# A change to a kernel

A Trainium2 kernel in raw Bass. Each change is traced through the code before it is run; then its result is given, and at the end why.

## The inputs

From the reference program:

~~~python
kernel_name = 'mk_adj_preln_d4_adj_r2_d4a346'
~~~

The reference program's inputs, by name, type and shape:

~~~text
x: float32 [4096, 128]
adj: float32 [4096, 4096]
L0_gnn_weight: float32 [128, 128]
L0_gnn_bias: float32 [128]
L1_gnn_weight: float32 [256, 128]
L2_gnn_W: float32 [128, 128]
L3_gnn_W1: float32 [128, 128]
L3_gnn_b1: float32 [128]
L3_gnn_W2: float32 [128, 128]
L3_gnn_b2: float32 [128]
~~~

## The kernel

This version passes the check below. Parts that the changes do not touch are left out, as marked.

~~~python
import numpy as np
import concourse.bass as bass
from concourse import mybir
from contextlib import ExitStack
F32, BF16, F8, I32, U32 = (mybir.dt.float32, mybir.dt.bfloat16, mybir.dt.float8e4, mybir.dt.int32,
                           mybir.dt.uint32)
F32R = mybir.dt.float32r
ALU = mybir.AluOpType
ACT = mybir.ActivationFunctionType
AX = mybir.AxisListType.X
ts, ds = bass.ts, bass.ds
P = 128
G = 4
# ... lines 14 to 19 left out
TOP = 4
LIST = 16
MAIN = 5
# ... lines 23 to 36 left out
def program(nc, x, adj, w0, b0, w1, w2, w31, b31, w32, b32, out):
    N, F = x.shape
    NT = N // P
    NG = NT // G
    FE = F + 1
# ... lines 42 to 44 left out
    with ctx:
        def sb(name, shape, dt):
            return ctx.enter_context(nc.sbuf_tensor(name, shape, dt))
        def sem(name):
            return ctx.enter_context(nc.semaphore(name))
# ... lines 50 to 56 stand in the diff
        ring3 = sb("adj_ring", [P, RING - 1, G, G * P], F32R)
        sb("ring_end", [P, (NT * FW * 2 - (RING - 1) * G * G * P * 4) // 4], F32)
        partsA = spare[:, :].rearrange("p (t w) -> p t w", t=NT)
        partsB = sb("partsB", [P, NT, FW], BF16)
        side = sb("side", [P, NT, F], F32)
        with ExitStack() as shared:
            rows = shared.enter_context(nc.sbuf_tensor("rows", [P, 2, N], F32))
        over_sel = rows[:, 0, 0:NT * P // 2].bitcast(BF16).rearrange("p (t s) -> p t s", t=NT)
        over_rows = rows[:, 1, :].rearrange("p (t f) -> p t f", t=NT)
        halves = sb("layer_halves", [P, NT, 2, F], F32R)
        rec = (side[:, :, :].rearrange("p t f -> p (t f)")[:, 0:NT * (OVER + 1)].bitcast(BF16)
               .rearrange("p (t k w) -> p t k w", t=NT, k=2))
        panel = sb("panel", [P, G, NT, P], F8)
        first = sb("first", [P, 2, NT, P], F8)
        wide = sb("wide", [P, NT, F], F32)
        zT = wide[:, :, :].rearrange("p t f -> p (t f)")
# ... lines 73 to 79 stand in the diff
                gath[:, 1, 2 * MAIN + FIRSTS + 1:3 * MAIN + FIRSTS + 1, :]]
        running = gath[:, 0, MAIN:MAIN + FIRSTS, :].rearrange("p (a q) f -> p a (q f)", a=2)
        firsts_all = gath[:, 1, MAIN:MAIN + G, :].rearrange("p q f -> p (q f)")
        ring1 = sb("adj_ring_last", [P, G, G * P], F32R)
        wideT = sb("product_turned", [P, 2, G * P], F32)
        sb("gath_end", [P, 2 * (LIST + 8) * F - (G + 2) * G * P], F32)
        gsc = sb("gsc", [P, G, FE], F32)
        rem = sb("rem", [P, G, FE], F32)
        agg = sb("agg", [P, G, FE], F32)
        xg = sb("xg", [P, G, F], F32)
        hn = sb("hn", [P, G, F], F32)
        hT = sb("hT", [P, G * P], F32)
# ... lines 92 to 96 left out
        W = {k: sb(k, [P, F], F32) for k in ("W0", "W1a", "W1b", "W2", "W31", "W32")}
# ... lines 98 to 112 left out
        rest = sb("rest", [P, NT * 7], F32)
        rest2 = sb("rest2", [P, NT * 7], F32)
# ... lines 115 to 117 left out
        IDX = sb("IDX", [P, NT, LIST], I32)
# ... lines 119 to 153 left out
        d2, d2c, dist, simil = (sb(k, [P, G, TOP], F32) for k in ("d2", "d2_floored", "dist", "simil"))
        ssum, sdeg, sstd, sinv = (sb(k, [P, G], F32) for k in ("sim_sum", "second_degree", "second_std", "second_inv"))
        at = 4 * P + 4 * G * F
        TI, S = (spare[:, at + k * 2 * NT * TOP:at + (k + 1) * 2 * NT * TOP].bitcast(dt)
                     .rearrange("p (t k) -> p t k", k=TOP) for k, dt in ((0, I32), (1, F32)))
        at += 6 * NT * TOP
        top_v, top_i = (spare[:, at + k * 16 * G:at + (k + 1) * 16 * G].bitcast(dt)
                        .rearrange("p (q k) -> p q k", k=8) for k, dt in ((0, F32), (1, U32)))
        zs = spare[:, 0:4 * P].bitcast(F32).rearrange("p (r c) -> p r c", r=2)
        fin = spare[:, 4 * P:4 * P + 4 * G * F].bitcast(F32).rearrange("p (r q f) -> p r q f", r=2, q=G)
        D2INV = sb("D2INV", [P, NT], F32)
# ... lines 165 to 171 stand in the diff
        psT, psW = bank[6], bank[7]
        pool_bank = [bank[0], bank[1], bank[4], bank[5]]
        psV = psT
        tri_bank = [bank[2], bank[3]]
# ... lines 176 to 178 left out
        sq_junk = bank[4][:, :].rearrange("p (q f) -> p q f", q=G)
# ... lines 180 to 187 left out
        s_x = sem("x_group_ready")
# ... lines 189 to 196 left out
        s_side = sem("side_ready")
        s_gsc = sem("operand_ready")
# ... lines 199 to 212 left out
        s_sum = sem("layer_product_taken")
# ... lines 214 to 228 left out
        s_gen_used = sem("general_chunk_used")
        s_gen = sem("general_chain")
        s_load = [sem(f"panel_loaded{i}") for i in range(G)]
        s_tri = sem("first_codes_in_psum")
        s_first = sem("first_chunk_ready")
        s_fp = sem("first_features_in_psum")
# ... lines 235 to 241 stand in the diff
        s_firsts_all = sem("firsts_of_group_ready")
        s_turned = sem("firsts_turned")
        s_max_post = sem("overflow_joined")
# ... lines 245 to 282 left out
        s_keyused = sem("key_row_used")
        s_top = sem("top_chain")
        s_topi = sem("top_lists_ready")
# ... lines 286 to 293 left out
        s_g2 = sem("last_features_stored")
        s_fin = sem("output_ready")
        s_out = [sem(f"output_stored{i}") for i in range(2)]
        s_last = sem("last_chain")
        waited = {k: sem(f"{k}_has_waited") for k in ("pe", "act", "dve", "pool")}
        block = ctx.enter_context(nc.Block())
        class Count:
            def __init__(self, base):
                self.base, self.k = base, 0
            def up(self):
                self.k += 1
                return self.base + self.k
# ... lines 306 to 337 left out
        def grp(t, g):
            return t[:, ds(g * G, G)]
        def turns(eng, body, first=0):
            body(first, True)
            with eng.Fori(first + 1, NG) as g:
                body(g, False)
        @block.sync
        def _(sp):
# ... lines 346 to 368 left out
            def turn(g, peeled):
                for q in range(G):
                    load_rows(g, q, peeled)
                    if not (peeled and q == 0):
                        if q:
                            store_panel(g, q - 1)
                        else:
                            store_panel(g - 1, G - 1)
# ... lines 377 to 394 left out
            with sp.If(short > 0):
                with sp.Fori(0, NT) as t:
                    with sp.Fori(0, N // 64) as c:
                        m = t * (N // 64) + c
                        sp.wait_ge(s_gen_used, m + 1)
                        sp.dma_start(general_mask[:, :], adj[ts(t, P), ts(c, 64)]).then_inc(s_gen_m, 16)
# ... lines 401 to 403 left out
            def load_overflow(g):
                sp.wait_ge(s_over_stored, 16 * (g + 1))
# ... lines 406 to 408 left out
            with sp.Fori(1, NG) as g:
                for c in range(NG):
                    sp.wait_ge(s_tri, NT * (g - 1) + BPB * (c + 1))
                    load_piece(g, c)
                load_overflow(g - 1)
            for ps in range(1, 4):
                if ps == 3:
                    for c in range(NG):
                        sp.wait_ge(s_lprod, (2 * NG - 1) * G + c // 2 + 1)
                        load_piece(0, c)
                    for g, c in FIRST_PAIR:
                        wait_widened(sp, g, c)
                        load_piece(g + 1, c) if g == 0 else load_piece(2, c)
                    with sp.Fori(3, NG) as g:
                        for c in range(NG):
                            wait_widened(sp, g - 1, c)
                            load_piece(g, c)
                def turn(g, peeled):
                    for q in range(G):
                        if peeled and ps == 1:
                            sp.wait_ge(s_tri, NT * (NG - 1) + 2 * BPB * (q + 1))
                        elif peeled and ps == 3:
                            wait_widened(sp, NG - 1, 2 * q)
                            wait_widened(sp, NG - 1, 2 * q + 1)
                        else:
                            sp.wait_ge(s_lprod, (g + (ps - 1) * NG) * G + q - G + 1)
# ... lines 435 to 441 stand in the diff
            pe.wait_ge(s_const, 8)
            pe.wait_ge(s_w0, 16)
            def aux_transposes(s, g, to=psT):
                pe.wait_ge(s_norm, g + s * NG + 1)
                if s:
                    pe.wait_ge(s_side, 1 + (g if s == 1 else NG if s == 2 else g + NG))
                for q in range(G):
                    i = pe.transpose(to[:, q * P:(q + 1) * P], hn[:, q, :], ident[:, :])
                i.then_inc(s_hTp, 1)
            def aux_products(s, g, to=(psW, psV)):
                pe.wait_ge(s_hT, g + s * NG + 1)
                pe.wait_ge(s_gsc, g + SPLIT_OF_PREP[s] * NG + 1)
# ... lines 454 to 475 left out
            def product_chunk(g, q, c, wait_parts):
                t = g * G + q
                if wait_parts:
                    pe.wait_ge(s_parts, c + 1)
                    if c == 3:
                        pe.wait_ge(s_gsc, NG + 1)
# ... lines 482 to 496 left out
            def turn(g, peeled):
                for q in range(1 if peeled else 0, G):
                    before = (g, q - 1) if q else (g - 1, G - 1)
                    for c in range(NT // BPB):
                        if c % 2 == 0:
                            transposes(g, q, c // 2)
                        product_chunk(*before, c, peeled and q == 1)
# ... lines 504 to 590 left out
            def product(u, g, q, ps, j0=0, j1=NT):
                if j0 == 0:
                    pe.wait_ge(s_load[q], 16 * (g + (ps - 1) * NG + 1))
                    pe.wait_ge(s_sum, (g + (ps - 1) * NG) * G + q + 1)
                    pe.sem_inc(waited["pe"], 1)
                i = blocks(u, q, j0, j1)
                if j1 == NT:
                    i.then_inc(s_lprod, 1)
# ... lines 599 to 686 left out
            pe.wait_ge(s_sum, 2 * NT + 4)
# ... lines 688 to 693 left out
            def keys(g, first_tile=False):
                for q in range(G):
                    t = g * G + q
                    pe.wait_ge(s_zs, t + 1)
                    for c in range(8):
# ... lines 699 to 706 left out
                        o = bank[c]
                        pe.matmul(o[:, :], zs[:, q % 2, :], zT[:, c * 512:(c + 1) * 512], start=True, stop=False)
                        pe.matmul(o[:, :], ones3[:, :], SQT[:, c * 512:(c + 1) * 512], start=False, stop=True
                                  ).then_inc(s_key, 1)
            keys(0, True)
            with pe.Fori(1, NG) as g:
# ... lines 713 to 721 stand in the diff
            for s, k in ((s_panel, 2), (s_first, 2), (s_side, 1), (s_keyrow, 8), (s_main_clear, G)):
                act.sem_inc(s, k)
            def std_of(s, g):
# ... lines 725 to 727 left out
            def hT_of(s, g, of=psT):
                act.wait_ge(s_hTp, g + s * NG + 1)
                act.activation(hT[:, :], of[:, :], ACT.Relu).then_inc(s_hT, 1)
            def side_of(s, g, of=psV):
                act.wait_ge(s_hw, g + s * NG + 1)
                act.copy(grp(side, g), of[:, :].rearrange("p (q f) -> p q f", q=G)).then_inc(s_side, 1)
            def part0(u, g):
                act.wait_ge(s_gsc, g + u * NG + 2)
                act.copy(part(u, g, 0), gsc[:, :, :]).then_inc(s_p0, 1)
# ... lines 737 to 739 left out
            def split(u, g):
                part0(u, g)
                part1(u, g)
# ... lines 743 to 748 left out
            def evac_chunk(t, q, c):
                act.wait_ge(s_tr, 4 * t + c + 1)
                act.sem_inc(waited["act"], 1)
# ... lines 752 to 778 left out
            def turn(g, peeled):
                for q in range(G):
                    if not (peeled and q == 0):
                        evac_panel(g, q, peeled)
                    if q == 1 and not peeled:
                        feat_store(g - 1)
                        part0(1, g - 1)
                    if q == 3 and not peeled:
                        part1(1, g - 1)
# ... lines 788 to 866 left out
            def turn(g, peeled):
                if not peeled:
                    after(3, 2, g - 1, ball_in)
                std_of(2, g)
# ... lines 871 to 888 left out
            def take_wide(g, r, first_pair=False):
                if not first_pair:
# ... lines 891 to 896 stand in the diff
            def turn(g, peeled):
                if not peeled:
# ... lines 899 to 904 stand in the diff
            with act.Fori(1, NG - 1) as g:
                turn(g, False)
            widen(0, 0, True)
            widen(0, 2, True)
            widen(0, 3, True)
# ... lines 910 to 915 stand in the diff
            ball_ln(NG - 1)
            widen(1, 2)
# ... lines 918 to 921 left out
            widen(1, 6)
            hT_of(3, NG - 1)
# ... lines 924 to 929 stand in the diff
            take_wide(1, 1, True)
            def z_out(g):
                act.wait_ge(s_zTp, g + 1)
                act.copy(zT[:, ds(g * G * P, G * P)], psT[:, :]).then_inc(s_zT, 1)
                act.wait_ge(s_sqTp, g + 1)
                act.copy(SQT[0:3, ds(g * G * P, G * P)], psW[0:3, :].bitcast(BF16)[:, 0:G * P]).then_inc(s_sqT, 1)
            def wide_turn(g, r, second=False, last=False):
# ... lines 937 to 953 left out
            wide_turn(NG - 1, 1, last=True)
# ... lines 955 to 959 left out
                act.activation(simil[:, :, :], dist[:, :, :], ACT.Exp, scale=-0.5).then_inc(s_exp, 1)
            def second_std(g):
# ... lines 962 to 970 stand in the diff
            def turn(g, peeled, second_group=False, last=False):
                for q in range(G):
                    t = g * G + q
                    if not (last and q == G - 1):
                        if not (peeled and q == 0):
                            act.wait_ge(s_key, 8 * t)
                        act.copy(zs[:, (q + 1) % 2, :], zT[:, ts(t + 1, P)]).then_inc(s_zs, 1)
                    act.wait_ge(s_keyused, t + 1)
                    for c in range(8):
                        if peeled and q == 0 and c == 6:
                            z_out(NG - 1)
                        act.wait_ge(s_key, 8 * t + c + 1)
                        act.copy(rows[:, q % 2, c * 512:(c + 1) * 512], bank[c][:, :]).then_inc(s_keyrow, 1)
                    if not peeled:
                        if q == 1:
                            similarities(g - 1)
                            if not second_group:
                                last_operand(g - 2)
                        if q == 2 and not second_group:
                            part1(5, g - 2)
                        if q == (2 if last else 3):
                            second_std(g - 1)
# ... lines 993 to 1003 left out
            act.wait_ge(s_g2, 16 * NG)
            with act.Fori(0, NG // 2) as h:
                for r in range(2):
                    g = h * 2 + r
                    act.wait_ge(s_fin, g + 1)
                    act.dma_start(out[ds(g * G * P, G * P), :].rearrange("(t p) f -> p t f", p=P),
                                 fin[:, r, :, :]).then_inc(s_out[r], 16)
            for r in range(2):
                act.wait_ge(s_out[r], 16 * (NG // 2))
        @block.gpsimd
        def _(pool):
            pool.iota(blank[:, :], pattern=[[0, LIST * P // BLANKS], [P, BLANKS // P]], base=0,
                      channel_multiplier=1, allow_small_or_imprecise_dtypes=True).then_inc(s_const, 1)
            pool.memset(ident[:, :], 0.0).then_inc(s_const, 1)
            pool.wait_ge(s_const, 2)
            pool.affine_select(out=ident[:, :], in_=ident[:, :], compare_op=ALU.not_equal, fill=1.0, base=0,
                               pattern=[[-1, P]], channel_multiplier=1).then_inc(s_const, 1)
            pool.iota(code_row[:, :], pattern=[[-1, P]], base=P, channel_multiplier=0,
                      allow_small_or_imprecise_dtypes=True)
            pool.iota(block_code[:, :, :], pattern=[[-P, NT], [0, 7]], base=N - P, channel_multiplier=0,
                      allow_small_or_imprecise_dtypes=True)
# ... lines 1025 to 1030 stand in the diff
            pool.memset(upto[:, :], 16.0).then_inc(s_upto, 1)
            pool.memset(eps_ln[:, :], LN_EPS)
            pool.memset(eps_dist[:, :], DISTANCE_EPS)
            pool.memset(ones_col[:, :], 1.0)
            pool.memset(ones3[:, :], 1.0)
            pool.memset(gsc[:, :, F:FE], 1.0).then_inc(s_const, 1)
# ... lines 1037 to 1039 left out
            pool.affine_select(out=tri[:, :], in_=ident[:, :], compare_op=ALU.is_ge, fill=-1.0, base=0,
                               pattern=[[-1, P]], channel_multiplier=1).then_inc(s_const, 1)
            pool.affine_select(out=ones3[:, :], in_=ones3[:, :], compare_op=ALU.is_ge, fill=0.0, base=2,
                               pattern=[[0, P]], channel_multiplier=-1).then_inc(s_const, 1)
            pool.sem_inc(s_rem, 1)
            pool.sem_inc(s_found1, 1)
            def remainder(u, g):
                pool.wait_ge(s_p0, g + u * NG + 1)
                pool.tensor_tensor(rem[:, :, :], gsc[:, :, :], part(u, g, 0), ALU.subtract).then_inc(s_rem, 1)
            def part2(u, g):
                m = g + THIRD[u] * NG
                pool.wait_ge(s_p1, m + 1)
                pool.tensor_tensor(part(u, g, 2), rem[:, :, :], part(u, g, 1), ALU.subtract).then_inc(s_parts, 1)
                pool.wait_ge(s_parts, m + 1)
            def split(u, g):
                remainder(u, g)
                part2(u, g)
            pool.wait_ge(s_upto, 1)
            pool.affine_select(out=upto[:, :], in_=upto[:, :], compare_op=ALU.is_ge, fill=0.0, base=0,
                               pattern=[[1, NG]], channel_multiplier=-1).then_inc(s_upto, 1)
# ... lines 1060 to 1129 left out
            def turn(g, peeled):
                if not peeled:
                    pool.wait_ge(s_counted, 3 * g)
                for q in range(G):
                    count_lists(g, q, peeled)
                    if q == 0 and not peeled:
                        own_rows(g - 1)
                        remainder(1, g - 1)
                    if q == 2 and not peeled:
                        part2(1, g - 1)
                pool.tensor_scalar(blank_now[:, :, :], listed[:, :, :], 0.0, None, ALU.is_equal
                                   ).then_inc(s_list_idx, 1)
                pool.wait_ge(s_list_idx, ISTEPS_OF_LIST * g + 1)
                pool.tensor_tensor(blank_now[:, :, :], blank_now[:, :, :],
                                   blank[:, :].unsqueeze(1).to_broadcast([P, G, LIST]), ALU.mult
                                   ).then_inc(s_list_idx, 1)
                pool.wait_ge(s_list_idx, ISTEPS_OF_LIST * g + 2)
                pool.tensor_tensor(blank_now[:, :, :], blank_now[:, :, :], listed[:, :, :], ALU.subtract
                                   ).then_inc(s_list_idx, 1)
                pool.wait_ge(s_list_idx, ISTEPS_OF_LIST * g + 3)
                pool.sem_inc(waited["pool"], 1)
                pool.tensor_scalar(list_idx[:, :, :], blank_now[:, :, :], 1.0, float(N), ALU.mult, ALU.add
                                   ).then_inc(s_list_idx, 1)
# ... lines 1153 to 1190 left out
            def store_overflow(g):
                pool.wait_ge(s_over_max, g + 1)
                pool.sem_inc(waited["pool"], 1)
                pool.indirect_dma_start(over_dram, bass.IndirectOffsetOnAxis(over_now[:, OVER:OVER + 1], axis=0),
                                        over_max, None).then_inc(s_over_stored, 16)
            def turn(g, peeled):
                for q in range(G):
                    gathers(g, q)
                    if q == 1:
                        rows_landed(g, q)
                        overflow_gathers(g)
                    if q == 3:
                        store_overflow(g)
# ... lines 1204 to 1208 left out
            def low(u, g):
                pool.wait_ge(s_p0, g + u * NG + 1)
                pool.tensor_tensor(halves[:, ds(g * G, G), 1, :], gsc[:, :, 0:F],
                                   halves[:, ds(g * G, G), 0, :].bitcast(F32), ALU.subtract).then_inc(s_rem, 1)
# ... lines 1213 to 1215 left out
            with pool.Fori(0, NG - 2) as g:
# ... lines 1217 to 1222 left out
            widen(0, 6)
            low(4, NG - 1)
            widen(1, 7)
# ... lines 1226 to 1272 stand in the diff
            def bias3(k):
                return B[k][:, :].unsqueeze(1).to_broadcast([P, G, F])
            def normalise(s, g):
                n = g + s * NG
                dve.wait_ge(s_x, n + 1)
                for q in range(G):
                    i = dve.bn_stats(st[:, q, :], xg[:, q, :])
                i.then_inc(s_stats, 1)
                dve.wait_ge(s_stats, n + 1)
                dve.sem_inc(waited["dve"], 1)
# ... lines 1283 to 1294 left out
            def operand(s, g, of=psW):
# ... lines 1296 to 1298 left out
                ps = of[:, :].rearrange("p (q f) -> p q f", q=G)
                if s == 3:
                    dve.tensor_tensor(gsc[:, :, 0:F], ps, per_row(grp(DINV, g)), ALU.mult).then_inc(s_gsc, 1)
                else:
                    dve.tensor_copy(gsc[:, :, 0:F], ps).then_inc(s_gsc, 1)
            def first_stats(g, r):
# ... lines 1305 to 1308 left out
                dve.sem_inc(waited["dve"], 1)
# ... lines 1310 to 1344 left out
            def take_product(u, T, q):
                dve.wait_ge(s_lprod, T + 1)
                w = WIDTH[u]
                dve.tensor_reduce(agg[:, q, 0:w], bank[q][:, 0:3 * w].rearrange("p (k f) -> p f k", k=3),
                                  axis=AX, op=ALU.add).then_inc(s_sum, 1)
# ... lines 1350 to 1380 left out
            def lists(g, q, peeled, second):
                t = g * G + q
                before = (g, q - 1) if q else (0 if second else g - 1, G - 1)
# ... lines 1384 to 1408 left out
                dve.tensor_reduce(agg[:, q, :], bank[q % 2][:, 0:FW].rearrange("p (k f) -> p f k", k=3),
                                  axis=AX, op=ALU.add).then_inc(s_agg, 1)
# ... lines 1411 to 1418 left out
            def turn(g, peeled, second=False):
                for q in range(G):
                    lists(g, q, peeled, second)
# ... lines 1422 to 1620 left out
            def remainder(g):
                dve.wait_ge(s_p0, g + 2 * NG + 1)
                dve.tensor_tensor(rem[:, :, :], gsc[:, :, :], part(2, g, 0), ALU.subtract).then_inc(s_rem, 1)
            def part2(g):
                dve.wait_ge(s_p1, g + 2 * NG + 1)
                dve.tensor_tensor(part(2, g, 2), rem[:, :, :], part(2, g, 1), ALU.subtract).then_inc(s_parts, 1)
            def turn(g, peeled, second=False, last=False):
                before = 0 if second else g - 1
# ... lines 1629 to 1741 left out
            def turn(g, peeled):
                for q in range(G):
                    take_product(2, g * G + q, q)
                if not peeled:
                    operand_ball(g - 1)
                c = Count(5 * NG + g * 2)
                dve.wait_ge(s_sum, (g + 1) * G + 4)
                dve.wait_ge(s_side, g + 2)
                dve.tensor_tensor(tmp[:, :, :], agg[:, :, 0:F], grp(side, g), ALU.add).then_inc(s_post, 1)
                dve.wait_ge(s_post, c.up())
                dve.tensor_tensor(xg[:, :, :], grp(X, g), tmp[:, :, :], ALU.add).then_inc(s_x, 1)
                dve.tensor_tensor(grp(X, g), grp(X, g), tmp[:, :, :], ALU.add).then_inc(s_post, 1)
                dve.wait_ge(s_post, c.up())
                normalise(2, g)
                dve.wait_ge(s_norm, g + 2 * NG + 1)
                half_square(g)
# ... lines 1758 to 1804 left out
            def turn(g, peeled):
                for q in range(G):
                    take_product(3, (g + NG) * G + q, q)
                if not peeled:
                    operand(3, g - 1)
                dve.wait_ge(s_sum, (g + NG + 1) * G + 4)
                ball_out(g)
                c = Count(7 * NG + g)
                dve.tensor_tensor(xg[:, :, :], grp(X, g), tmp[:, :, :], ALU.add).then_inc(s_x, 1)
                dve.tensor_tensor(grp(X, g), grp(X, g), tmp[:, :, :], ALU.add).then_inc(s_post, 1)
                dve.wait_ge(s_post, c.up())
                normalise(3, g)
            turns(dve, turn)
            operand(3, NG - 1)
            def turn(g, r, peeled=False):
# ... lines 1820 to 1824 left out
                dve.tensor_tensor(tmp[:, :, :], bank[2 + r][:, :].rearrange("p (q f) -> p q f", q=G),
                                  per_row(grp(DINV, g)), ALU.mult).then_inc(s_post, 1)
                dve.wait_ge(s_post, c.up())
                dve.sem_inc(s_back_used, 1)
                dve.tensor_tensor(tmp[:, :, :], tmp[:, :, :], bias3("b31"), ALU.add).then_inc(s_post, 1)
                dve.wait_ge(s_post, c.up())
                dve.scalar_tensor_tensor(xg[:, :, :], tmp[:, :, :], SLOPE, tmp[:, :, :], ALU.mult, ALU.max).then_inc(s_z, 1)
# ... lines 1832 to 1836 left out
                dve.tensor_copy(grp(SQ, g), sqg[:, :]).then_inc(s_post, 1)
# ... lines 1838 to 1842 left out
                dve.tensor_tensor(sqr[:, :], sqh[:, :], sqp[:, :, 0], ALU.subtract).then_inc(s_post, 1)
# ... lines 1844 to 1846 left out
                dve.tensor_tensor(sqp[:, :, 2], sqr[:, :], sqp[:, :, 1], ALU.subtract).then_inc(s_post, 1)
                dve.wait_ge(s_post, c.up())
                assert c.k == 12
                dve.sem_inc(s_sqp, 1)
            turn(0, 0, True)
            turn(1, 1)
# ... lines 1853 to 1862 stand in the diff
                dve.tensor_copy(grp(S, g), simil[:, :, :]).then_inc(s_w, 1)
                dve.tensor_reduce(ssum[:, :], simil[:, :, :], axis=AX, op=ALU.add).then_inc(s_w, 1)
            def second_degree(g):
                dve.wait_ge(s_w, 2 * (g + 1))
                dve.tensor_tensor(sdeg[:, :], ssum[:, :], grp(DEG, g), ALU.add).then_inc(s_sdeg, 1)
# ... lines 1868 to 1879 stand in the diff
                for q in range(G):
                    t = g * G + q
                    dve.wait_ge(s_keyrow, 8 * (t + 1) + 8)
                    if q == 0 and not first_group:
                        dve.wait_ge(s_topi, 2 * before + 1)
                    dve.sem_inc(waited["dve"], 1)
                    dve.max(top_v[:, q, :], rows[:, q % 2, :]).then_inc(s_top, 1)
                    if not first_group:
                        if q == 0:
                            distances(before)
                        if q == 1:
                            take_similarities(before)
                        if q == 3:
                            second_inverse(before)
                    dve.wait_ge(s_top, t + 1)
# ... lines 1895 to 1907 stand in the diff
                turn(g, False)
            def top_values(q):
                t = NT - G + q
                dve.wait_ge(s_keyrow, 8 * (t + 1) + 8)
                dve.max(top_v[:, q, :], rows[:, q % 2, :]).then_inc(s_top, 1)
            def top_indices(q):
                t = NT - G + q
                dve.wait_ge(s_top, t + 1)
                dve.max_index(top_i[:, q, :], top_v[:, q, :], rows[:, q % 2, :]).then_inc(s_keyused, 1)
            dve.wait_ge(s_topi, 2 * (NG - 2) + 1)
# ... lines 1918 to 1929 left out
            dve.scalar_tensor_tensor(d2[:, :, :], top_v[:, :, 0:TOP], -2.0, per_row(grp(SQ, NG - 1), TOP),
                                     ALU.mult, ALU.add).then_inc(s_topi, 1)
            dve.wait_ge(s_topi, 2 * NG - 1)
# ... lines 1933 to 1936 left out
            second_inverse(NG - 1)
            scaled_rows(NG - 1)
# ... lines 1939 to 1977 stand in the diff
    import concourse.bacc as bacc
    from concourse.bass_utils import run_bass_kernel_spmd as run
    nc = bacc.Bacc("TRN2", target_bir_lowering=False, num_devices=1)
    arrays, args = {}, []
    for name in _INS:
        a = np.ascontiguousarray(inputs[name])
        arrays[f"in_{name}"] = a
        args.append(nc.dram_tensor(f"in_{name}", a.shape, mybir.dt.from_np(a.dtype), kind="ExternalInput").ap())
    out = nc.dram_tensor("out_x", inputs['x'].shape, F32, kind="ExternalOutput").ap()
    program(nc, *args, out)
    return run(nc, [arrays], core_ids=[0]).results[0]["out_x"]
~~~

## The check

Each version is built for the chip and then run in the instruction-level simulator with its race detector on. The run must end, and the outputs must be finite and agree with the reference within bounds. A version can fail by a data race, a semaphore race, a deadlock, NaN or inf, wrong values, a read of memory that it has not written, or a refusal by the build. The simulator fills memory that was never written with NaN and refuses most reads of bytes that still belong to an earlier tile.

## Change 1, to the kernel above

~~~diff
--- before.py
+++ after.py
@@ -50,7 +50,8 @@
         adjT_dram = nc.dram_tensor("adjT_panels", (NT, P, NT * P // 2), BF16).ap()
         feat_dram = nc.dram_tensor("pool_features", (N + BLANKS, F), F32).ap()
         over_dram = nc.dram_tensor("overflow_maxima", (N + BLANKS, F), F32).ap()
-        g2_dram = nc.dram_tensor("last_features", (N, F), F32).ap()
+        side_dram = nc.dram_tensor("last_rows", (N, F), F32).ap()
+        column_dram = nc.dram_tensor("nearest_columns", (NG, P, G * TOP), BF16).ap()
         X = sb("X", [P, NT, F], F32)
         with ExitStack() as shared:
             spare = shared.enter_context(nc.sbuf_tensor("partsA", [P, NT * FW], BF16))
@@ -73,7 +74,9 @@
         with ExitStack() as shared:
             gath = shared.enter_context(nc.sbuf_tensor("gath", [P, 2, LIST + 8, F], F32))
         over_gath = gath[:, 0, MAIN + FIRSTS:MAIN + FIRSTS + OVER, :]
-        near = [gath[:, i // G, (i % G) * TOP:(i % G + 1) * TOP, :] for i in range(2 * G)]
+        near_a = gath[:, :, :, :].rearrange("p a s f -> p (a s) f")
+        near_b = spare[:, 4096:4096 + 4 * G * TOP * F].bitcast(F32).rearrange("p (s f) -> p s f", f=F)
+        EARLY_GROUPS = 6
         over_max = gath[:, 1, MAIN + FIRSTS, :]
         main = [gath[:, 0, 0:MAIN, :], gath[:, 1, 0:MAIN, :],
                 gath[:, 1, MAIN + FIRSTS + 1:2 * MAIN + FIRSTS + 1, :],
@@ -165,7 +168,28 @@
         own_code = D2INV
         first_mv = [mv, d2[:, :, 0:nc.vector.BN_AGGR_DIM]]
         first_std = [std, v[0]]
+        at += 32 * G
+        top_now = spare[:, at - 16 * G:at].bitcast(I32).rearrange("p (q k) -> p q k", k=8)
+        NK = G * TOP
+        near_col = spare[:, at:at + 2 * NK].bitcast(F32)
+        near_and = spare[:, at + 2 * NK:at + 4 * NK].bitcast(I32).rearrange("p (q k) -> p q k", k=TOP)
+        near_lo = spare[:, at + 4 * NK:at + (4 + NG) * NK].rearrange("p (g c) -> p g c", g=NG)
+        lo_all = [rows[:, 0, r * NK * 64:(r + 1) * NK * 64].bitcast(BF16) for r in range(2)]
+        col_hot = [rows[:, 0, (r + 2) * NK * 64:(r + 3) * NK * 64].bitcast(BF16) for r in range(2)]
+        tile_ge = rows[:, 1, 0:NK * (NT + 1)].rearrange("p (c b) -> p c b", b=NT + 1)
+        tile_hot = [rows[:, 1, (r + 1) * 1024:(r + 1) * 1024 + NK * NT].rearrange("p (c b) -> p c b", b=NT)
+                    for r in range(2)]
+        looked = rows[:, 1, 3072:3072 + TOP * 3 * NT].rearrange("p (c k b) -> p c k b", c=TOP, k=3)
+        d2_rest = rest[:, 0:NT]
+        d2_parts = rest2[:, 0:3 * NT // 2].bitcast(BF16).rearrange("p (k b) -> p k b", k=3)
+        tile_start = sb("tile_start", [P, NT + 1], F32)
+        own_column = sb("own_column", [P, 1], F32)
+        d2_near = sb("d2_near", [P, G, TOP], F32)
         sg = sb("sg", [P, G, TOP], F32)
+        slots = ([near_a[:, i, :] for i in range(2 * (LIST + 8))] + [near_b[:, i, :] for i in range(2 * G * TOP)]
+                 + [W[k][:, :] for k in ("W0", "W1a", "W1b", "W2")]
+                 + [t[:, k * F:(k + 1) * F] if t is hT else t[:, k, :] for t in (hn, hT, xg) for k in range(TOP)])
+        near = [slots[(t % (EARLY_GROUPS * G)) * TOP:(t % (EARLY_GROUPS * G) + 1) * TOP] for t in range(NT)]
         ring = [ring3[:, k, :, :] for k in range(RING - 1)] + [ring1[:, :, :]]
         piece = panel[:, :, :, :].rearrange("p q b i -> p (q b i)").rearrange("p (c q n) -> p c q n", c=NG, q=G)
         bank = [ctx.enter_context(nc.psum_tensor(f"bank{i}", [P, 512], F32)) for i in range(8)]
@@ -235,7 +259,16 @@
         s_fp_used = sem("first_features_taken")
         s_idx = sem("indices_staged")
         s_gath = [sem(f"rows_gathered{i}") for i in range(G)]
-        s_gath2 = [sem(f"nearest_gathered{i}") for i in range(2 * G)]
+        s_gath2 = [sem(f"nearest_gathered{i}") for i in range(G)]
+        s_and = sem("nearest_columns_split")
+        s_cols = sem("nearest_columns_ready")
+        s_cols_stored = sem("nearest_columns_stored")
+        s_lo = [sem(f"nearest_columns_loaded{r}") for r in range(2)]
+        s_hot = sem("column_one_hot_ready")
+        s_tile_hot = sem("tile_one_hot_chain")
+        s_d2p = sem("second_inverse_parts")
+        s_look = sem("second_inverse_in_psum")
+        s_look_used = sem("second_inverse_taken")
         s_gath_used = sem("gathered_used")
         s_tree = sem("pairwise_maxima")
         s_own = sem("own_rows_ready")
@@ -435,7 +468,30 @@
                         load_panel(g, q)
                     if peeled and ps == 1:
                         load_overflow(NG - 1)
-                turns(sp, turn)
+                if ps < 3:
+                    turns(sp, turn)
+                else:
+                    turn(0, True)
+            def store_columns(g):
+                sp.wait_ge(s_cols, g + 1)
+                sp.dma_start(column_dram[g, :, :], near_lo[:, g, :]).then_inc(s_cols_stored, 16)
+            def load_columns(g):
+                sp.wait_ge(s_cols_stored, 16 * (g + 1))
+                if g < 2:
+                    sp.wait_ge(s_keyused, NT - 1 + 2)
+                else:
+                    sp.wait_ge(s_hot, g - 1)
+                sp.dma_start(lo_all[g % 2], column_dram[g, :, :].rearrange("p c -> (p c)").partition_broadcast(P)
+                             ).then_inc(s_lo[g % 2], 16)
+            for g in range(NG - 1):
+                store_columns(g)
+            load_columns(0)
+            load_columns(1)
+            store_columns(NG - 1)
+            for g in range(1, NG):
+                turn(g, False)
+                if g + 1 < NG:
+                    load_columns(g + 1)
             sp.wait_ge(s_g2, 16 * NG)
         @block.tensor
         def _(pe):
@@ -713,9 +769,27 @@
                 keys(g)
             pe.wait_ge(s_keyrow, 8 * NT + 8)
             first_products(5, 3, None)
-            with pe.Fori(1, NG) as g:
-                for q in range(G):
+            def look_up(g, r):
+                pe.wait_ge(s_hot, g + 1)
+                pe.wait_ge(s_d2p, 4)
+                pe.wait_ge(s_look_used, g * G + 1)
+                pe.sem_inc(waited["pe"], 1)
+                for q in range(G):
+                    for k in range(TOP):
+                        i = pe.matmul(bank[4 + q][:, k * 3 * NT:(k + 1) * 3 * NT],
+                                      col_hot[r][:, (q * TOP + k) * P:(q * TOP + k + 1) * P],
+                                      d2_parts[:, :, :].rearrange("p k b -> p (k b)"), start=True, stop=True)
+                    i.then_inc(s_look, 1)
+            def last_products(g, r):
+                product(5, g, 0, 3)
+                look_up(g, r)
+                for q in range(1, G):
                     product(5, g, q, 3)
+            look_up(0, 0)
+            last_products(1, 1)
+            with pe.Fori(1, NG // 2) as h:
+                last_products(2 * h, 0)
+                last_products(2 * h + 1, 1)
         @block.scalar
         def _(act):
             act.wait_ge(s_const, 8)
@@ -891,6 +965,10 @@
                     act.wait_ge(s_back, g - 1)
                 act.wait_ge(s_slot, NG * (g + 1) if not first_pair else 2 * NG - 1 + g)
                 act.copy(wideT[:, r, :], bank[r][:, :]).then_inc(s_wideT, 1)
+            def store_rows(g):
+                act.wait_ge(s_side, NG + g + 2)
+                act.dma_start(side_dram[ds(g * G * P, G * P), :].rearrange("(t p) f -> p t f", p=P),
+                              grp(side, g)).then_inc(s_g2, 16)
             def high(u, g):
                 act.wait_ge(s_gsc, g + u * NG + 2)
                 act.copy(halves[:, ds(g * G, G), 0, :], gsc[:, :, 0:F]).then_inc(s_p0, 1)
@@ -899,6 +977,7 @@
                     hT_of(3, g - 1)
                     side_of(3, g - 1)
                     high(4, g - 1)
+                    store_rows(g - 1)
                 ball_out(g)
                 std_of(3, g)
             turn(0, True)
@@ -910,6 +989,7 @@
             hT_of(3, NG - 2)
             side_of(3, NG - 2)
             high(4, NG - 2)
+            store_rows(NG - 2)
             widen(0, 5)
             widen(1, 0)
             ball_norms(NG - 1)
@@ -924,6 +1004,7 @@
             widen(0, 7)
             side_of(3, NG - 1)
             high(4, NG - 1)
+            store_rows(NG - 1)
             widen(2, 0)
             take_wide(0, 0, True)
             widen(2, 2)
@@ -962,9 +1043,6 @@
                 act.wait_ge(s_sdeg, g + 1)
                 act.activation(sstd[:, :], sdeg[:, :], ACT.Sqrt).then_inc(s_sstd2, 1)
             def last_operand(g):
-                act.wait_ge(s_gsc, g + 5 * NG + 2)
-                act.dma_start(g2_dram[ds(g * G * P, G * P), :].rearrange("(t p) f -> p t f", p=P),
-                              gsc[:, :, 0:F]).then_inc(s_g2, 16)
                 part0(5, g)
             act.wait_ge(s_zT, NG - 1)
             act.copy(zs[:, 0, :], zT[:, 0:P]).then_inc(s_zs, 1)
@@ -1025,6 +1103,10 @@
             pool.iota(row_code[:, :], pattern=[[P, NT]], base=-N, channel_multiplier=1,
                       allow_small_or_imprecise_dtypes=True)
             pool.iota(own_code[:, :], pattern=[[-P, NT]], base=N, channel_multiplier=-1,
+                      allow_small_or_imprecise_dtypes=True)
+            pool.iota(tile_start[:, :], pattern=[[P, NT + 1]], base=0, channel_multiplier=0,
+                      allow_small_or_imprecise_dtypes=True)
+            pool.iota(own_column[:, :], pattern=[[0, 1]], base=0, channel_multiplier=1,
                       allow_small_or_imprecise_dtypes=True)
             pool.memset(ones_bf[:, :], 1.0)
             pool.memset(over_before[:, :], 0.0)
@@ -1226,47 +1308,74 @@
             with pool.Fori(2, NG) as g:
                 for c in ON_POOL:
                     widen(g, c)
-            with pool.Fori(0, NG) as g:
-                split(5, g)
             pool.wait_ge(s_g2, 16 * NG)
-            near_idx = [IDX[:, r, :] for r in range(2)]
-            def stage_near(g, r):
-                pool.tensor_copy(near_idx[r], TI[:, ds(g * G, G), :].rearrange("p q k -> p (q k)")).then_inc(s_idx, 1)
-            def last_gathers(g, r, q):
-                t = g * G + q
-                pool.wait_ge(s_sum, 2 * NT + t + 2)
-                if q == 0:
-                    pool.wait_ge(s_idx, NT + g + 1)
+            def nearest(g, q):
+                pool.wait_ge(s_keyused, g * G + q + 1 + 2)
                 pool.sem_inc(waited["pool"], 1)
                 for k in range(TOP):
-                    pool.indirect_dma_start(near[r * G + q][:, k, :], None, g2_dram,
-                                            bass.IndirectOffsetOnAxis(near_idx[r][:, q * TOP + k:q * TOP + k + 1], axis=0)
-                                            ).then_inc(s_gath2[r * G + q], 16)
-            def last_group(g, r, first_pair=False, last=False):
-                for q in range(G):
-                    if q == 2 and not last:
-                        if not (first_pair and r == 0):
-                            pool.wait_ge(s_gath_used, NT + g * G + 4)
-                        stage_near(g + 1, 1 - r)
-                    if not first_pair:
-                        pool.wait_ge(s_gath_used, NT + (g - 2) * G + q + 1 + 4)
-                    last_gathers(g, r, q)
-            stage_near(0, 0)
-            last_group(0, 0, True)
-            last_group(1, 1, True)
-            with pool.Fori(1, NG // 2 - 1) as h:
-                last_group(2 * h, 0)
-                last_group(2 * h + 1, 1)
-            pool.wait_ge(s_topi, 2 * NG)
-            last_group(NG - 2, 0)
-            last_group(NG - 1, 1, last=True)
+                    pool.indirect_dma_start(near[g * G + q][k], None, side_dram,
+                                            bass.IndirectOffsetOnAxis(top_now[:, q, k:k + 1], axis=0)
+                                            ).then_inc(s_gath2[q], 16)
+            def columns_of(g):
+                return grp(TI, g).rearrange("p q k -> p (q k)")
+            def near_columns(g):
+                pool.wait_ge(s_and, g + 1)
+                pool.tensor_copy(near_lo[:, g, :], near_and.rearrange("p q k -> p (q k)")).then_inc(s_cols, 1)
+            for g in range(EARLY_GROUPS):
+                for q in range(G):
+                    nearest(g, q)
+                    if q == 0 and g > 0:
+                        near_columns(g - 1)
+                    if q == 1 and g > 1:
+                        remainder(5, g - 2)
+                    if q == 2 and g > 1:
+                        part2(5, g - 2)
+            near_columns(EARLY_GROUPS - 1)
+            split(5, NG - 4)
+            near_columns(NG - 2)
+            for g in range(NG - 3, NG):
+                split(5, g)
+            near_columns(NG - 1)
+            def later_nearest(g):
+                pool.wait_ge(s_fin, g - EARLY_GROUPS + 1)
+                pool.sem_inc(waited["pool"], 1)
+                for q in range(G):
+                    for k in range(TOP):
+                        pool.indirect_dma_start(near[g * G + q][k], None, side_dram,
+                                                bass.IndirectOffsetOnAxis(TI[:, g * G + q, k:k + 1], axis=0)
+                                                ).then_inc(s_gath2[q], 16)
+            def one_hots(g, r):
+                pool.wait_ge(s_lo[r], 16 * (g // 2 + 1))
+                if g > 1:
+                    pool.wait_ge(s_look, G * (g - 1))
+                pool.tensor_scalar(col_hot[r].rearrange("p (c i) -> p c i", c=NK),
+                                   lo_all[r].rearrange("p (i c) -> p c i", c=NK),
+                                   own_column[:, 0:1], None, ALU.is_equal).then_inc(s_hot, 1)
+                pool.wait_ge(s_topi, 2 * (g + 1))
+                pool.tensor_copy(near_col, columns_of(g)).then_inc(s_tile_hot, 1)
+                pool.wait_ge(s_tile_hot, 4 * g + 1)
+                pool.tensor_tensor(tile_ge, near_col.unsqueeze(2).to_broadcast([P, NK, NT + 1]),
+                                   tile_start[:, :].unsqueeze(1).to_broadcast([P, NK, NT + 1]), ALU.subtract
+                                   ).then_inc(s_tile_hot, 1)
+                pool.wait_ge(s_tile_hot, 4 * g + 2)
+                pool.tensor_scalar(tile_ge, tile_ge, 0.0, None, ALU.is_ge).then_inc(s_tile_hot, 1)
+                pool.wait_ge(s_tile_hot, 4 * g + 3)
+                if g > 1:
+                    pool.wait_ge(s_look_used, G * (g - 1) + 1)
+                pool.tensor_tensor(tile_hot[r], tile_ge[:, :, 0:NT], tile_ge[:, :, 1:NT + 1], ALU.subtract
+                                   ).then_inc(s_tile_hot, 1)
+                pool.wait_ge(s_tile_hot, 4 * g + 4)
+            for g in range(NG):
+                one_hots(g, g % 2)
+                if 2 <= g < 2 + NG - EARLY_GROUPS:
+                    later_nearest(g - 2 + EARLY_GROUPS)
         @block.vector
         def _(dve):
             V = [t[:, :] for t in v]
             dve.wait_ge(s_const, 8)
             dve.wait_ge(s_first_rows, 16)
             for s, k in ((s_gsc, 1), (s_agg, 2), (s_sum, 4), (s_code_used, 4), (s_fp_used, 4), (s_gath_used, 4), (s_over_clear, 1),
-                         (s_keyused, 2), (s_gen_used, 1), (s_x, NG)):
+                         (s_keyused, 2), (s_gen_used, 1), (s_x, NG), (s_look_used, 1)):
                 dve.sem_inc(s, k)
             def per_row(t2, width=F):
                 return t2.unsqueeze(2).to_broadcast([P, G, width])
@@ -1853,10 +1962,15 @@
             with dve.Fori(1, NG // 2) as h:
                 turn(2 * h, 0)
                 turn(2 * h + 1, 1)
+            def columns_in_tile(g):
+                if not isinstance(g, int) or g > 0:
+                    dve.wait_ge(s_cols, g)
+                dve.tensor_scalar(near_and, grp(TI, g), P - 1, None, ALU.bitwise_and).then_inc(s_and, 1)
             def distances(g):
                 dve.wait_ge(s_keyused, (g + 1) * G + 2)
                 dve.tensor_copy(grp(TI, g), top_i[:, :, 0:TOP]).then_inc(s_topi, 1)
                 dve.wait_ge(s_topi, 2 * (g + 1))
+                columns_in_tile(g)
                 dve.tensor_scalar(d2c[:, :, :], d2[:, :, :], 0.0, None, ALU.max).then_inc(s_d2, 1)
             def take_similarities(g):
                 dve.wait_ge(s_exp, g + 1)
@@ -1868,12 +1982,10 @@
             def second_inverse(g):
                 dve.wait_ge(s_sstd2, g + 1)
                 dve.reciprocal(sinv[:, :], sstd[:, :]).then_inc(s_sinv, 1)
-            def scaled_rows(g, first_group=False):
+            def scaled_rows(g):
                 dve.wait_ge(s_sinv, 2 * g + 1)
                 dve.tensor_copy(grp(D2INV, g), sinv[:, :]).then_inc(s_sinv, 1)
                 gsc_free(5, g)
-                if not first_group:
-                    dve.wait_ge(s_g2, 16 * g)
                 dve.tensor_tensor(gsc[:, :, 0:F], grp(side, g), per_row(sinv[:, :]), ALU.mult).then_inc(s_gsc, 1)
             def turn(g, first_group, second_group=False):
                 before = 0 if second_group else g - 1
@@ -1895,13 +2007,15 @@
                     if q == 3:
                         dve.scalar_tensor_tensor(d2[:, :, :], top_v[:, :, 0:TOP], -2.0, per_row(grp(SQ, g), TOP),
                                                  ALU.mult, ALU.add).then_inc(s_topi, 1)
+                    if not first_group:
+                        dve.wait_ge(s_gath2[q], 16 * TOP * g)
                     dve.sem_inc(waited["dve"], 1)
                     dve.max_index(top_i[:, q, :], top_v[:, q, :], rows[:, q % 2, :]).then_inc(s_keyused, 1)
                     if not first_group:
                         if q == 1:
                             second_degree(before)
                         if q == 3:
-                            scaled_rows(before, second_group)
+                            scaled_rows(before)
             turn(0, True)
             turn(1, False, True)
             with dve.Fori(2, NG - 1) as g:
@@ -1939,39 +2053,52 @@
             top_indices(3)
             dve.wait_ge(s_keyused, NT + 2)
             dve.tensor_copy(grp(TI, NG - 1), top_i[:, :, 0:TOP]).then_inc(s_topi, 1)
+            dve.wait_ge(s_topi, 2 * NG)
+            columns_in_tile(NG - 1)
             dve.wait_ge(s_sinv, 2 * NG)
-            def last(h, r, peeled):
-                g = 2 * h + r
-                c = Count(g * 16)
-                dve.tensor_copy(sg[:, :, :], grp(S, g)).then_inc(s_last, 1)
-                dve.wait_ge(s_last, c.up())
+            dve.tensor_copy(d2_parts[:, 0, :], D2INV[:, :]).then_inc(s_d2p, 1)
+            dve.wait_ge(s_d2p, 1)
+            dve.tensor_tensor(d2_rest, D2INV[:, :], d2_parts[:, 0, :], ALU.subtract).then_inc(s_d2p, 1)
+            dve.wait_ge(s_d2p, 2)
+            dve.tensor_copy(d2_parts[:, 1, :], d2_rest).then_inc(s_d2p, 1)
+            dve.wait_ge(s_d2p, 3)
+            dve.tensor_tensor(d2_parts[:, 2, :], d2_rest, d2_parts[:, 1, :], ALU.subtract).then_inc(s_d2p, 1)
+            LAST_STEPS = G * 6 + 3
+            def last(g):
+                r = g % 2
+                c = Count(g * LAST_STEPS)
                 for q in range(G):
                     t = g * G + q
-                    take_product(5, (g + 2 * NG) * G + q, q)
-                    dve.wait_ge(s_sum, (g + 2 * NG) * G + q + 5)
-                    dve.wait_ge(s_gath2[r * G + q], 16 * TOP * (h + 1))
-                    for k in range(TOP - 1):
-                        dve.scalar_tensor_tensor(agg[:, q, 0:F], near[r * G + q][:, k, :], sg[:, q, k:k + 1],
+                    take_product(5, 2 * NT + t, q)
+                    dve.wait_ge(s_look, t + 1)
+                    dve.wait_ge(s_tile_hot, 4 * (g + 1))
+                    dve.tensor_tensor(looked, bank[4 + q][:, 0:TOP * 3 * NT].rearrange("p (c k b) -> p c k b", c=TOP, k=3),
+                                      tile_hot[r][:, q * TOP:(q + 1) * TOP, :].unsqueeze(2).to_broadcast([P, TOP, 3, NT]),
+                                      ALU.mult).then_inc(s_look_used, 1)
+                    dve.wait_ge(s_look_used, t + 2)
+                    dve.tensor_reduce(d2_near[:, q, :], looked.rearrange("p c k b -> p c (k b)"), axis=AX, op=ALU.add
+                                      ).then_inc(s_last, 1)
+                    dve.wait_ge(s_last, c.up())
+                    dve.tensor_tensor(sg[:, q, :], S[:, t, :], d2_near[:, q, :], ALU.mult).then_inc(s_last, 1)
+                    dve.wait_ge(s_last, c.up())
+                    dve.wait_ge(s_sum, 2 * NT + t + 5)
+                    dve.wait_ge(s_gath2[q], 16 * TOP * (g + 1))
+                    for k in range(TOP):
+                        dve.scalar_tensor_tensor(agg[:, q, 0:F], near[t][k], sg[:, q, k:k + 1],
                                                  agg[:, q, 0:F], ALU.mult, ALU.add).then_inc(s_last, 1)
                         dve.wait_ge(s_last, c.up())
-                    dve.scalar_tensor_tensor(agg[:, q, 0:F], near[r * G + q][:, TOP - 1, :], sg[:, q, TOP - 1:TOP],
-                                             agg[:, q, 0:F], ALU.mult, ALU.add).then_inc(s_gath_used, 1)
-                dve.wait_ge(s_gath_used, NT + (g + 1) * G + 4)
                 dve.tensor_tensor(tmp[:, :, :], agg[:, :, 0:F], per_row(grp(D2INV, g)), ALU.mult).then_inc(s_last, 1)
                 dve.wait_ge(s_last, c.up())
                 dve.tensor_tensor(tmp[:, :, :], tmp[:, :, :], bias3("b32"), ALU.add).then_inc(s_last, 1)
                 dve.wait_ge(s_last, c.up())
-                if not peeled:
-                    dve.wait_ge(s_out[r], 8 * (g - r))
+                if g > 1:
+                    dve.wait_ge(s_out[r], 16 * (g // 2))
                 dve.tensor_tensor(fin[:, r, :, :], grp(X, g), tmp[:, :, :], ALU.add).then_inc(s_last, 1)
                 dve.wait_ge(s_last, c.up())
-                assert c.k == 16, c.k
+                assert c.k == LAST_STEPS, c.k
                 dve.sem_inc(s_fin, 1)
-            last(0, 0, True)
-            last(0, 1, True)
-            with dve.Fori(1, NG // 2) as h:
-                last(h, 0, False)
-                last(h, 1, False)
+            for g in range(NG):
+                last(g)
 _INS = ['x', 'adj', 'L0_gnn_weight', 'L0_gnn_bias', 'L1_gnn_weight', 'L2_gnn_W', 'L3_gnn_W1', 'L3_gnn_b1',
         'L3_gnn_W2', 'L3_gnn_b2']
 def kernel(**inputs):
~~~

### Trace

1. Hunks in order.
 - DRAM: `g2_dram` becomes `side_dram`, and `column_dram` is added.
 - Views: `near_a` on gath, `near_b` on spare.
 - Views on spare, `rows`, `rest` and `rest2`; new small tensors `tile_start`, `own_column`, `d2_near`; 96 `slots`.
 - Semaphores: `s_gath2` shrinks from 8 to 4; `s_and`, `s_cols`, `s_cols_stored`, `s_lo`, `s_hot`, `s_tile_hot`, `s_d2p`, `s_look`, `s_look_used` are new.
 - SP: pass 3 is unrolled, with column stores and broadcast loads.
 - PE: `look_up` into banks 4 to 7.
 - ACT: `store_rows` of `side`; the gsc store is gone.
 - Pool: two iotas, early gathers from `top_now`, `near_columns`, `one_hots`, `later_nearest`.
 - DVE: `columns_in_tile`, a wait before `max_index`, `d2_parts`, and a new `last`.

2. Sizes. The code gives N=4096, NT=32, NG=8, F=128. In spare, in bf16 elements, zs is 0-512, fin 512-2560, TI 2560-2816, S 2816-3072, top_v 3328-3392, and top_i 3392-3456, which equals `top_now`. Then near_col is 3456-3488, near_and 3488-3520, near_lo 3520-3648, and near_b 4096-12288. If RING is 4 the ring spans 24576 bytes, and `ring_end` needs spare to be at least that, which is 12288 elements. The views are disjoint. Slots are 48+32+4+12=96=6*16. New allocations are about 200 bytes.

3. Are the slots idle when gathers begin? `nearest(0,0)` waits `s_keyused` 3, after `max_index` of tile 0. That needs all eight key chunks, hence all of zT and the z transposes. Uses of wideT, the ring, hn, hT and xg lie before that. `side_dram` is complete through `pool.wait_ge(s_g2, 16 * NG)`. Each store waits `s_side` NG+g+2, which is the initial 1 plus NG+g+1 copies. This closes.

4. Index overwrite: `dve.wait_ge(s_gath2[q], 16 * TOP * g)` precedes `max_index`. At g=1 it is 64, after group 0. At g=6 it is 384, after groups 0 to 5, which are all the early ones. Group 7 overwrites group 6's indices, and no DMA reads those through top_now, because group 6 uses TI. Each of these waits is for everything issued so far on that semaphore, so the values are unambiguous.

5. Does the key phase stall? Pool in group g runs `nearest(g,0)`, then `near_columns(g-1)`, which needs `s_and` g. DVE gives it in `distances(g-1)` at q=0, before that `max_index`. `remainder(5,g-2)` needs ACT's part0 at q=1, and `part2` needs part1 at q=2. The rows ACT must copy first are released by earlier `max_index` calls. `columns_in_tile(6)` needs `s_cols` 6, given by `near_columns(5)` ahead of the splits, and `columns_in_tile(7)` needs 7. No cycle appears in the printed lines; the tail holding `distances(NG-2)` is left out.

6. Are the rows free? lo_all and col_hot lie in row buffer 0, whose last user is tile 30; the load waits `s_keyused` 33, which is exactly tile 30. tile_ge, tile_hot and looked lie in row buffer 1, used by tile 31. Pool waits only `s_topi` 2 at g=0, which looks too early. However, Pool has already passed `near_columns(NG - 1)`, which needs `s_and` 8, and DVE gives that after `s_keyused` NT+2. That closes the question.

7. Look-up values. col_hot[j, c, i] is 1 where lo[i,c]=j, so the matmul gives D2INV[lo, b] in 96 columns per neighbour, 384 in a bank. Each `start=True` clears bits, not data, as the Trainium skill's PSUM page states, so four closed products can share a bank. tile_hot is ge[b]-ge[b+1], one at the right tile. DVE reads one PSUM and one SBUF operand, and Pool touches no PSUM. The old gsc rows equal side times the inverse, so the product of S, d2_near and side agrees. The three-part bf16 split keeps precision.

8. Look-up ordering. `look_up(g)` waits `s_look_used` 4g+1 (initial 1), so the banks are drained. col_hot reuse waits `s_look` 4(g-1), and tile_hot reuse waits `s_look_used` 4(g-1)+1. `s_lo[0]` carries loads 0, 2, 4, 6; load 2 waits `s_hot` 1, after load 0 was awaited. Two loads in flight have two semaphores. Sound.

9. `s_cols_stored`. SP runs `for g in range(NG - 1): store_columns(g)`: seven DMAs, each adding 16 to one semaphore, with no wait for a completion between them. It then runs `load_columns(0)`, whose `sp.wait_ge(s_cols_stored, 16 * (g + 1))` is 16 while up to 112 can arrive. Does queue order save it? The Trainium skill's DMA page says completion is not FIFO per issuing engine, and that two DMAs in flight sharing a semaphore can fill each other's count. Store 0's early engines plus store 1's early ones can make 16. The other wait, `s_keyused` 33, says nothing about the completion of these stores. `load_columns(1)` waits 32 of the same 112. In `load_columns(2)` the wait is 48 and store 7 may also be in flight. So different increments can meet these waits, and the DRAM reads are not tied to their stores.

10. `s_gath2` late. `later_nearest(6)` is issued after `s_fin` 1 and `later_nearest(7)` after `s_fin` 2, with no wait on group 6's gathers between. Both add 64 to `s_gath2[q]`. `last(6)` waits 16*4*7=448 while the total can reach 512. Group 7's increments can stand in for group 6's. The removed code had eight semaphores and throttled by `s_gath_used`; here `s_fin` 2 only shows groups 0 and 1 finished.

11. Slot reuse by the late gathers: group 6 takes group 0's slots after `s_fin` 1, group 7 takes group 1's after `s_fin` 2. The end phase also moves: SP's `turn(1)` needs `s_lprod` 65 to 68 from group 0, and load 2 needs `s_hot` 1. PE, DVE and Pool then advance without a cycle.

12. Weighing. Addresses, values and the progress chain hold in the printed code. Two waits take an intermediate multiple of 16 on a semaphore with several unordered DMAs outstanding. The first met is `s_cols_stored` at 16; the second is `s_gath2[q]` at 448. In timing the stores are probably long finished, so values might come out right, but the ordering is not proven. A semaphore race at `load_columns(0)` is the forecast. Doubt remains over whether the checker credits same-queue completion order.

Verdict before the run: it fails with a semaphore race (chance of passing: 32 in 100).

### Result

The version failed with a semaphore race.

~~~text
SemaphoreRace: SP (I-653) waits for semaphore $177 nearest_columns_stored >= 16, which can be met by SP (I-639) (incremented it to 16) and also by SP (I-651) (incremented it to 112): on hardware the wait may pass after either.
~~~

## Trying a fix

Step 9 found this. I-653 is the wait for 16 in load_columns(0); I-639 is store 0 and I-651 is store 6, the seventh, which reaches 112. Each store must follow its predecessor's completion. Step 10's late s_gath2 race needs the same ordering between groups 6 and 7.

~~~diff
--- before.py
+++ after.py
@@ -475,4 +475,6 @@
             def store_columns(g):
                 sp.wait_ge(s_cols, g + 1)
+                if g:
+                    sp.wait_ge(s_cols_stored, 16 * g)
                 sp.dma_start(column_dram[g, :, :], near_lo[:, g, :]).then_inc(s_cols_stored, 16)
             def load_columns(g):
@@ -1339,4 +1341,6 @@
             def later_nearest(g):
                 pool.wait_ge(s_fin, g - EARLY_GROUPS + 1)
+                for q in range(G):
+                    pool.wait_ge(s_gath2[q], 16 * TOP * g)
                 pool.sem_inc(waited["pool"], 1)
                 for q in range(G):
~~~

Each store now starts after 16 * g, so any increment beyond a load's count follows the counted ones. Pool waits for 384 before group 6 and 448 before group 7; the gathers behind those counts are already issued, so no cycle arises. No space is added. The remaining risk is a fault in the long new tail, hidden until now by the first message. Chance of passing: 71 in 100.

The patched version passed the check.

The run confirms that chaining the stores removes the reported race; the version was not run on a chip. It is a cure and gives up overlap among the column stores and between the gathers of groups 6 and 7. "Each store must follow its predecessor's completion" is too strong: a semaphore per store would also do. In the same way, groups 6 and 7 need not be chained if their gathers raise different semaphores. The `s_gath2` hunk was not tested alone, and its 384 wait repeats what `s_fin` already orders.

## Why change 1 failed

The rule rests on the Trainium skill's DMA page: a wait for a count is unsound when a DMA that it does not count can raise the same semaphore while the DMAs that it counts are in flight. An uncounted increment is safe only when it is ordered after the wait or after the increments that the wait counts.

The column stores are new, so nothing protected them before. For the gathers, the old code had eight semaphores and the throttle on `s_gath_used`.

The same rule covers the late gathers: group 7's increments can help to meet the wait for 448 in `last(6)`, because they are ordered neither after that wait nor after group 6's increments.

The DMA page describes stale data from exactly this sharing, so a chip could be harmed too, though the stores are issued far apart and stale bytes are likely rare (not run).

The trace in hindsight. Step 9 decided it. Step 10's second fault is not named by the message, since the run stopped at the first; the patched version orders those groups too, but no run showed that fault alone. Step 12's "Two waits" is too few: step 9 had itself named the waits for 32 and 48 on `s_cols_stored` beside the one for 16. Step 12's doubt about same-queue completion order is settled for this wait: the checker gives no such credit to the stores' increments on their shared semaphore. Step 2's "If RING is 4" was a guess on a left-out constant, and step 5 left the tail of the key phase open. The pass of the patched version shows that neither stopped the run in the simulator.

To carry over. When a change issues several DMAs on one semaphore before waiting for the first one's count, compare each awaited value with the total that can already be issued. If they differ, look for what orders each uncounted increment after the wait or after the counted increments. A shared issuing queue does not. A wait on a compute semaphore does not by itself; it does so where its increment itself follows a wait for the earlier DMAs: `s_keyused` does this for the early gathers, since `max_index` comes after the wait on `s_gath2[q]`. Where nothing orders them, make the issue wait for the earlier completions or use separate semaphores.
